# A change to a kernel

A Trainium2 kernel in raw Bass. Each change is traced through the code before it is run; then its result is given, and at the end why.

## The inputs

From the reference program:

~~~python
kernel_name = 'mk_metaformer_d1_conv_nchw256_r4_f57372'
_drawn_inputs = setup_inputs
def setup_inputs(seed: int=0):
    np.random.seed(seed)
    _w = jnp.asarray
    def _rec_inputs():
        import jax
        import jax.numpy as jnp
        _gk = jax.random.key(seed)
        x = -7.109e-05 + 0.9999 * jax.random.normal(jax.random.fold_in(_gk, 1), (16, 64, 32, 32), jnp.float32)
        return x
    x = _rec_inputs()
    def _L0_conv_setup():
        import jax, jax.numpy as jnp
        import numpy as np
        B, C, H, W_ = (16, 64, 32, 32)
        key = jax.random.key(seed)
        k1, k2 = jax.random.split(key)
        x = jax.random.normal(k1, (B, C, H, W_), dtype=jnp.float32)
        Wm = jax.random.normal(k2, (C, C), dtype=jnp.float32) * (1.0 / np.sqrt(C))
        b = jnp.zeros((C,), dtype=jnp.float32)
        return {'x': x, 'W': Wm, 'b': b}
    _L0_conv_all = _L0_conv_setup()
    _L0_conv_in = {k: v for k, v in _L0_conv_all.items() if k in ('W', 'b')}
    del _L0_conv_all
    def _L0_ffn_setup():
        import math
        import jax, jax.numpy as jnp
        import numpy as np
        CAPACITY_FACTOR = 1.25
        key = jax.random.key(seed)
        ks = jax.random.split(key, 5)
        B, L, D, F, E = (8, 2048, 64, 256, 8)
        h = jax.random.normal(ks[0], (B, L, D), dtype=jnp.float32)
        gate_w = jax.random.normal(ks[1], (D, E), dtype=jnp.float32) * 0.02
        gate_b = jnp.zeros((E,), dtype=jnp.float32)
        w1 = jax.random.normal(ks[2], (E, D, F), dtype=jnp.float32) * (1.0 / math.sqrt(D))
        b1 = jnp.zeros((E, F), dtype=jnp.float32)
        w2 = jax.random.normal(ks[3], (E, F, D), dtype=jnp.float32) * (1.0 / math.sqrt(F))
        b2 = jnp.zeros((E, D), dtype=jnp.float32)
        return {'h': h, 'gate_w': gate_w, 'gate_b': gate_b, 'w1': w1, 'b1': b1, 'w2': w2, 'b2': b2}
    _L0_ffn_all = _L0_ffn_setup()
    _L0_ffn_in = {k: v for k, v in _L0_ffn_all.items() if k in ('gate_w', 'gate_b', 'w1', 'b1', 'w2', 'b2')}
    del _L0_ffn_all
    return {'x': x, 'L0_conv_W': _L0_conv_in['W'], 'L0_conv_b': _L0_conv_in['b'], 'L0_ffn_gate_w': _L0_ffn_in['gate_w'], 'L0_ffn_gate_b': _L0_ffn_in['gate_b'], 'L0_ffn_w1': _L0_ffn_in['w1'], 'L0_ffn_b1': _L0_ffn_in['b1'], 'L0_ffn_w2': _L0_ffn_in['w2'], 'L0_ffn_b2': _L0_ffn_in['b2']}
def setup_inputs(seed=0):
    import zlib
    import numpy as np
    out = dict(_drawn_inputs(seed))
    spreads = {'L0_conv_b': (0.0, 0.529),
     'L0_ffn_gate_b': (0.0, 0.1),
     'L0_ffn_b1': (0.0, 0.8),
     'L0_ffn_b2': (0.0, 0.8)}
    factors = {}
    for name, (base, spread) in spreads.items():
        noise = np.random.default_rng([zlib.crc32(name.encode()), seed]).standard_normal(out[name].shape)
        drawn = base * np.exp(spread * noise) if base else spread * noise
        out[name] = jnp.asarray(drawn.astype(out[name].dtype))
    for name, factor in factors.items():
        out[name] = (out[name] * factor).astype(out[name].dtype)
    return out
~~~

## The kernel

This version passes the check below. Parts that the changes do not touch are left out, as marked.

~~~python
import concourse.bass as bass
from concourse import mybir
from contextlib import ExitStack
NB, C, HW = 16, 64, 1024
P = 128
NG = NB // 2
TT = HW // P
S = 2 * TT
E, F = 8, 256
NTOK = NB * HW
CAP = -(-NTOK * 5 // (4 * E))
SLOTS = E * CAP
ROW = C + 2
ST = CAP // P
UT = 4
NU = ST // UT
YB = 5
WP = 3 * F
SIDE = 32
RSQRT_SEED = float(0x5F3759DF)
class Group:
    def __init__(self, loop, offset):
        self.g = 2 * loop + offset
        self.u = offset % 2
        self.half = loop + offset // 2
class Turn:
    def __init__(self, loop, offset, front=True, back=True, ahead=True):
        self.i = 2 * loop + offset
        self.front = Group(loop, offset) if front else None
        self.back = Group(loop, offset - 1) if back else None
        self.ahead = Group(loop, offset + 1) if ahead else None
def unit_at(k, local):
    k, local = k + local // (2 * NU), local % (2 * NU)
    return k, local, 2 * NU * k + local, 2 * k + local // NU, local // NU, local % NU, local % 2
def build(nc, x, conv_w, conv_b, gate_w, gate_b, w1, b1, w2, b2, const, dft, out):
    fp32, bf16, u32, i32 = mybir.dt.float32, mybir.dt.bfloat16, mybir.dt.uint32, mybir.dt.int32
    ALU, ACT, AX = mybir.AluOpType, mybir.ActivationFunctionType, mybir.AxisListType
    slot_rows = nc.dram_tensor("slot_rows", (SLOTS, ROW), fp32, kind="Internal").ap()
    token_out = nc.dram_tensor("token_out", (NTOK, C), fp32, kind="Internal").ap()
    w_parts = nc.dram_tensor("w_parts", (E, P, WP), bf16, kind="Internal").ap()
    b_parts = nc.dram_tensor("b_parts", (3, E, C), bf16, kind="Internal").ap()
    x_rows = x.rearrange("b c h w -> (b c) (h w)")
    out_rows = out.rearrange("b c h w -> (b c) (h w)")
    with ExitStack() as ctx:
        def sb(name, shape, dt=fp32):
            return ctx.enter_context(nc.sbuf_tensor(name, shape, dt))
        def ps(name, shape):
            return ctx.enter_context(nc.psum_tensor(name, shape, fp32))
        def sem(name):
            return ctx.enter_context(nc.semaphore(name))
# ... lines 51 to 56 left out
        ident, centre, before, ones, dft_rows, own_q, scan_keep, e_less_8, token_of = views
# ... lines 58 to 77 left out
        ones3 = sb("ones3", [3, P], bf16)
        ident_b = sb("ident_b", [P, P], bf16)
        empty_row = sb("empty_row", [P, ST, ROW])
        zero_row = sb("zero_row", [P, S, C])
# ... lines 82 to 85 left out
        x1 = sb("x1", [P, S, C])
        x1_all = sb("x1_all", [P, NG, HW])
        x1T = sb("x1T", [P, HW])
        sq2 = sb("sq2", [P, S, C])
# ... lines 90 to 101 left out
        cf_exp = sb("cf_exp", [C, 2])
        cf_den = sb("cf_den", [C, 2])
        cf_col = sb("cf_col", [C, 2])
        sf_all = sb("sf_all", [P, 2, 4, TT])
        sf = sb("sf", [P, S])
        lg = sb("lg", [P, 2, E, TT])
        lgb = sb("lgb", [P, 2, E, TT])
        top = sb("top", [P, S])
        below = sb("below", [P, 2, E, TT])
        cand = sb("cand", [P, 2, E, TT])
        expo = sb("expo", [P, 2, E, TT])
        den = sb("den", [P, S])
        pick = sb("pick", [P, S])
        hot = sb("hot", [P, 2, E, TT])
        run = sb("run", [P, 2, E, TT])
        carry = sb("carry", [P, E])
        start = sb("start", [P, 2, E])
        place = sb("place", [P, 2, E, TT])
        own = sb("own", [P, 2, E, TT])
        rank = sb("rank", [P, S])
        slot_f = sb("slot_f", [P, S])
        over = sb("over", [P, S])
        token_f = sb("token_f", [P, S])
        rows = [sb(f"rows{i}", [P, S, ROW]) for i in range(2)]
        slots = [sb(f"slots{i}", [P, S], u32) for i in range(2)]
        slot_in = [sb(f"slot_in{i}", [P, ST, ROW]) for i in range(2)]
        x_split = [sb(f"x_split{i}", [P, ST, 3, C], bf16) for i in range(2)]
        x_rest = sb("x_rest", [P, ST, C])
        meta = [sb(f"meta{i}", [P, ST, 2]) for i in range(2)]
        xT = [sb(f"xT{i}", [P, 2, 4 * P], bf16) for i in range(2)]
        hid = [sb(f"hid{i}", [P, 2, 4 * P]) for i in range(2)]
        bad = sb("bad", [P, UT, C])
        neg = sb("neg", [P, UT, C])
        pos = sb("pos", [P, UT, C])
        edge = sb("edge", [P, UT, C])
        edge_free = sb("edge_free", [P, 1])
        pool_zero = sb("pool_zero", [P, 1])
        pool_tick = sb("pool_tick", [P, 1])
        ys = [sb(f"ys{i}", [P, UT, C]) for i in range(YB)]
        y_in = [x_in[i][:].rearrange("p (h t c) -> p h t c", h=2, t=TT) for i in range(2)]
        total = [sq1, xn]
        o_sb = [tile[:].rearrange("p s c -> p (s c)") for tile in (mix, sq2)]
        psX = ps("psX", [P, HW])
        psC = ps("psC", [P, HW])
        psD = ps("psD", [P, HW])
        psT = ps("psT", [P, 512])
        psM = ps("psM", [P, 512])
        psTb = psT[:].bitcast(bf16)
        p_freq = psT[0:4 * S, 0:2 * P]
        p_col = psT[0:C, 256:258]
        p_z = psT[0:C, 258:260]
        p_cf = psT[:, 0:P]
        p_sf = psM[:, 0:C]
        p_log = psM[:, P:2 * P]
        p_base = psD[:, 512:512 + 2 * E]
        p_sum = psD[:, 512 + 2 * E:512 + 3 * E]
        centre_in = sem("centre_in")
        const_in = sem("const_in")
        gw_zero = sem("gw_zero")
        zero_set = sem("zero_set")
        eps_set = sem("eps_set")
        ones_set = sem("ones_set")
        pool_ticked = sem("pool_ticked")
        weights_in = sem("weights_in")
        big_in = sem("big_in")
        setup_mm = sem("setup_mm")
        setup_done = sem("setup_done")
        empty_set = sem("empty_set")
        slot_init = sem("slot_init")
        token_init = sem("token_init")
        x_loaded = [sem(f"x_loaded{i}") for i in range(2)]
        x_centred = sem("x_centred")
        x_turned = sem("x_turned")
        squared1 = sem("squared1")
        squared2 = sem("squared2")
        xn_done = sem("xn_done")
        mean_done = sem("mean_done")
        col_mm = sem("col_mm")
        col_done = sem("col_done")
        freq_mm = sem("freq_mm")
        freq_done = sem("freq_done")
        cf_mm = sem("cf_mm")
        cf_exp_done = sem("cf_exp_done")
        sf_mm = sem("sf_mm")
        sf_read = sem("sf_read")
        cf_col_done = sem("cf_col_done")
        colb_done = sem("colb_done")
        cf_read = sem("cf_read")
        squares_summed = [sem(f"squares_summed{i}") for i in range(2)]
        log_done = [sem(f"log_done{i}") for i in range(2)]
        root_done = [sem(f"root_done{i}") for i in range(2)]
        mean_split = sem("mean_split")
        x1_done = sem("x1_done")
        x1_kept = sem("x1_kept")
        x1_turned = sem("x1_turned")
        x1T_done = sem("x1T_done")
        x1_centred = sem("x1_centred")
        logits_mm = sem("logits_mm")
        logits_read = sem("logits_read")
        below_done = sem("below_done")
        exp_done = sem("exp_done")
        numbered = sem("numbered")
        run_done = sem("run_done")
        base_mm = sem("base_mm")
        base_read = sem("base_read")
        rows_done = sem("rows_done")
        slots_done = sem("slots_done")
        rows_out = [sem(f"rows_out{i}") for i in range(2)]
        dve_step = sem("dve_step")
        first_slots = sem("first_slots")
        slot_loaded = [sem(f"slot_loaded{i}") for i in range(2)]
        w_loaded = [sem(f"w_loaded{i}") for i in range(2)]
        parts_done = sem("parts_done")
        parts_left = sem("parts_left")
        parts_kept = sem("parts_kept")
        x_part1 = sem("x_part1")
        x_left = sem("x_left")
        x_part2 = sem("x_part2")
        x_part3 = sem("x_part3")
        meta_done = sem("meta_done")
        b1_done = sem("b1_done")
        slots_turned = sem("slots_turned")
        xT_done = sem("xT_done")
        hid_mm = sem("hid_mm")
        hid_done = sem("hid_done")
        y_mm = sem("y_mm")
        y_read = sem("y_read")
        y_done = sem("y_done")
        y_out = [sem(f"y_out{i}") for i in range(YB)]
        y_loaded = [sem(f"y_loaded{i}") for i in range(2)]
        total_done = sem("total_done")
        out_turned = sem("out_turned")
        out_copied = sem("out_copied")
        stored = [sem(f"stored{i}") for i in range(2)]
        N_CONST = 2 * 16
        N_WEIGHTS = 6 * 16
        N_BIG = 3 * 16
        N_SETUP = 4
        FIRST_STEPS = 7
        TURN_STEPS = 25
        LAST_STEPS = 18
        SET_STEPS = 4
        A_STEPS = SET_STEPS + FIRST_STEPS + (NG - 1) * TURN_STEPS - 1 + LAST_STEPS
        def wait_past(engine, semaphore, value):
            if not isinstance(value, int) or value > 0:
                engine.wait_ge(semaphore, value)
        def each_turn(engine, body):
            body(Turn(0, 0, back=False))
            body(Turn(0, 1))
            body(Turn(0, 2))
            with engine.Fori(1, NG // 2 - 1) as k:
                for o in range(2):
                    body(Turn(k, 1 + o))
            body(Turn(0, NG - 1, ahead=False))
            body(Turn(0, NG, front=False, ahead=False))
        def each_pair(engine, body):
            body(0, False)
            with engine.Fori(1, E // 2 - 1) as k:
                body(k, False)
            body(E // 2 - 1, True)
        FIRST, OTHERS = slice(0, UT), slice(UT, ST)
        def pieces(k, u, cols):
            return 2 * k + u + (1 if cols.stop == UT else 2)
        block = ctx.enter_context(nc.Block())
        @block.sync
        def _(sp):
            sp.dma_start(kc[:, 0:2 * P], const[:, 0:2 * P]).then_inc(centre_in, 16)
            sp.dma_start(x_in[0][:], x_rows[0:P, :]).then_inc(x_loaded[0], 16)
            sp.dma_start(kc[:, 2 * P:], const[:, 2 * P:]).then_inc(const_in, 16)
            sp.dma_start(dft_cols[:], dft.rearrange("k (a n) -> k a n", a=2)).then_inc(const_in, 16)
            sp.dma_start(gb8[:], gate_b.partition_broadcast(P)).then_inc(weights_in, 16)
            sp.dma_start(cw[:], conv_w).then_inc(weights_in, 16)
            sp.dma_start(cb[:], conv_b.rearrange("(a n) -> a n", a=1)).then_inc(weights_in, 16)
# ... lines 275 to 283 left out
            def load_x(k, u):
                sp.wait_ge(x_turned, 2 * k + u + 1)
                sp.dma_start(x_in[u][:], x_rows[bass.ds((2 * k + u + 2) * P, P), :]).then_inc(x_loaded[u], 16)
            for u in range(2):
                load_x(0, u)
            for g in range(NG):
                sp.dma_start(token_out[g * S * P:(g + 1) * S * P, :].rearrange("(p j) c -> p j c", p=P),
                             zero_row[:]).then_inc(token_init, 16)
            for h in range(2):
                sp.dma_start(w1_all[h * C:(h + 1) * C, :, :], w1.rearrange("e d f -> d e f")).then_inc(big_in, 16)
            sp.dma_start(b2_all[:], b2).then_inc(big_in, 16)
            with sp.Fori(1, NG // 2 - 1) as k:
                for u in range(2):
                    load_x(k, u)
# ... lines 298 to 301 left out
            def load_slots(k, u):
                sp.dma_start(slot_in[u][:], slot_rows[bass.ds((2 * k + u) * CAP, CAP), :]
                             .rearrange("(p j) c -> p j c", p=P)).then_inc(slot_loaded[u], 16)
            def load_weights(k, u):
                e = 2 * k + u
                sp.dma_start(wp[u][:], w_parts[bass.ds(e, 1), :, :].rearrange("a p n -> (a p) n")).then_inc(w_loaded[u], 16)
                sp.dma_start(bp[u][:], b_parts[:, bass.ds(e, 1), :].rearrange("p a n -> p (a n)")).then_inc(w_loaded[u], 16)
                sp.dma_start(w2_in[u][:], w2[bass.ds(e, 1), :, :].rearrange("a (h f) c -> f (a h) c", h=2)).then_inc(w_loaded[u], 16)
# ... lines 310 to 312 left out
            for u in range(2):
                sp.wait_ge(rows_out[u], NG // 2 * S * 16)
            first = slot_rows[0:CAP, :].rearrange("(p j) c -> p j c", p=P)
            sp.dma_start(slot_in[0][:, 0:UT, :], first[:, 0:UT, :]).then_inc(first_slots, 16)
# ... lines 317 to 321 left out
                    load_slots(k + 1, u)
                    sp.wait_ge(y_mm, (2 * k + u + 1) * NU)
                    load_weights(k + 1, u)
            def load_y(g, u):
                sp.dma_start(y_in[u], token_out[bass.ds(g * S * P, S * P), :]
                             .rearrange("(h p t) c -> p h t c", h=2, p=P)).then_inc(y_loaded[u], 16)
            for b in range(YB):
                sp.wait_ge(y_out[b], E * UT * 16)
            for u in range(2):
                load_y(u, u)
            with sp.Fori(0, NG // 2 - 1) as k:
                for u in range(2):
                    sp.wait_ge(total_done, 2 * k + u + 1)
                    load_y(2 * k + u + 2, u)
            for u in range(2):
                sp.wait_ge(stored[u], NG // 2 * 16)
        @block.gpsimd
        def _(pool):
            pool.wait_ge(zero_set, 1)
            pool.wait_ge(slot_init, E * 16)
            def tick():
                nc.gpsimd.tensor_tensor(pool_tick[:], pool_zero[:], pool_zero[:], ALU.add).then_inc(pool_ticked, 1)
            def dispatch(T):
                G = T.back
                if G is None:
                    return
                wait_past(pool, pool_ticked, G.g)
                pool.wait_ge(slots_done, G.g + 1)
                pool.wait_ge(rows_done, G.g + 1)
                pool.wait_ge(numbered, G.g + 1)
                tick()
                for s in range(S):
                    pool.indirect_dma_start(
                        out=slot_rows, out_offset=bass.IndirectOffsetOnAxis(ap=slots[G.u][:, s:s + 1], axis=0),
                        in_=rows[G.u][:, s, :], in_offset=None,
                        bounds_check=SLOTS - 1, oob_is_err=False).then_inc(rows_out[G.u], 16)
            each_turn(pool, dispatch)
            pool.wait_ge(token_init, NG * 16)
            with pool.Fori(0, E // 2) as k:
                for local in range(2 * NU):
                    u, j = local // NU, local % NU
                    pool.wait_ge(pool_ticked, 2 * NU * k + local + NG)
                    pool.wait_ge(y_done, 2 * NU * k + local + 1)
                    tick()
                    ids = meta[u][:].bitcast(u32)
                    for i in range(UT):
                        n = UT * j + i
                        pool.indirect_dma_start(
                            out=token_out, out_offset=bass.IndirectOffsetOnAxis(ap=ids[:, n, 1:2], axis=0),
                            in_=ys[local % YB][:, i, :], in_offset=None,
                            bounds_check=NTOK - 1, oob_is_err=False).then_inc(y_out[local % YB], 16)
        @block.scalar
        def _(act):
            act.preload_act_table_set("natural_log_exp_and_others")
            def square_ahead(G):
                act.wait_ge(x_centred, G.g + 1)
                wait_past(act, squares_summed[0], G.g)
                nc.scalar.activation(sq1[:].rearrange("p s c -> p (s c)"), psC[:], ACT.Square).then_inc(squared1, 1)
            def rough_root(G, norm):
                act.wait_ge(squares_summed[norm], G.g + 1)
                nc.scalar.activation(logvar[norm][:], squares[norm][:], ACT.Ln, bias=eps[norm][:, 0:1],
                                     scale=1.0 / C).then_inc(log_done[norm], 1)
                act.wait_ge(log_done[norm], G.g + 1)
                nc.scalar.activation(root[norm][:], logvar[norm][:], ACT.Exp, scale=-0.5).then_inc(root_done[norm], 1)
            def a_turn(T):
                i = T.i
                if T.front:
                    act.wait_ge(col_mm, i + 1)
                    nc.scalar.copy(col[:], p_col).then_inc(col_done, 1)
                if T.back:
                    rough_root(T.back, 1)
                if T.front:
                    act.wait_ge(freq_mm, i + 1)
                    nc.scalar.copy(row_freq[:], p_freq).then_inc(freq_done, 1)
                    nc.scalar.activation(cf_exp[:], p_z, ACT.Exp, bias=ncb[:, 0:1], scale=-1.0).then_inc(cf_exp_done, 1)
                    act.wait_ge(cf_col_done, i + 1)
                    nc.scalar.copy(colb[:], cf_col[:].unsqueeze(2).to_broadcast([C, 2, P])).then_inc(colb_done, 1)
                if T.back:
                    act.wait_ge(below_done, i)
# ... lines 401 to 403 left out
                for half in range(2):
                    if T.front:
                        act.wait_ge(x1_turned, 2 * i + half + 1)
                        nc.scalar.copy(x1T[:, 512 * half:512 * (half + 1)], psT[:]).then_inc(x1T_done, 1)
                    if T.ahead and half == 0:
                        rough_root(T.ahead, 0)
                if T.front:
# ... lines 411 to 425 left out
            each_turn(act, a_turn)
            act.wait_ge(big_in, N_BIG)
            w1p = wp_all[:].rearrange("p e (a f) -> p e a f", a=3)
            nc.scalar.copy(w1p[:, :, 0, :], w1_all[:])
            nc.scalar.copy(w1p[C:P, :, 2, :], w1_all[C:P, :, :])
            nc.scalar.copy(bp_all[:, 0, :], b2_all[:]).then_inc(parts_done, 1)
            act.wait_ge(parts_left, 2)
            nc.scalar.copy(w1p[:, :, 1, :], w1_all[:])
            nc.scalar.copy(bp_all[:, 1, :], b2_all[:]).then_inc(parts_done, 1)
            def split_slots(k, u, part, cols=slice(0, ST)):
                if part == 1:
                    if cols.stop == UT:
                        act.wait_ge(first_slots, 16)
                    else:
                        act.wait_ge(slot_loaded[u], 16 * (k + 1))
                    wait_past(act, slots_turned, (2 * k + u - 1) * NU)
                    nc.scalar.copy(x_split[u][:, cols, 1, :], slot_in[u][:, cols, 0:C]).then_inc(x_part1, 1)
                else:
                    act.wait_ge(x_left, pieces(k, u, cols))
                    nc.scalar.copy(x_split[u][:, cols, 0, :], x_rest[:, cols, :]).then_inc(x_part2, 1)
            def take_turned(k, local):
                k, local, n, e, u, j, w = unit_at(k, local)
                act.wait_ge(slots_turned, n + 1)
                wait_past(act, hid_mm, n - 1)
                nc.scalar.copy(xT[w][:].rearrange("p a n -> p (a n)"), psTb).then_inc(xT_done, 1)
            def relu(k, local):
                k, local, n, e, u, j, w = unit_at(k, local)
                if j == 0:
                    act.wait_ge(b1_done, e + 1)
                act.wait_ge(hid_mm, n + 1)
                wait_past(act, y_mm, n - 1)
                for half in range(2):
                    last = nc.scalar.activation(hid[w][:, half, :], (psX, psC)[w][:, 512 * half:512 * (half + 1)],
                                                ACT.Relu, bias=b1_in[u][:, half:half + 1])
                last.then_inc(hid_done, 1)
            for part in (1, 2):
                split_slots(0, 0, part, FIRST)
            for part in (1, 2):
                split_slots(0, 0, part, OTHERS)
            take_turned(0, 0)
            take_turned(0, 1)
            relu(0, 0)
            def pair(k, last):
                for local in range(2 * NU):
                    if not last or local + 1 < 2 * NU:
                        relu(k, local + 1)
                    if not last or local + 2 < 2 * NU:
                        take_turned(k, local + 2)
                    nk, nu = (k, 1) if local < NU else (k + 1, 0)
                    if local % NU in (0, 1) and not (last and local >= NU):
                        split_slots(nk, nu, 1 + local % NU)
            each_pair(act, pair)
            def c_group(G):
                act.wait_ge(out_turned, G.g + 1)
                nc.scalar.copy(o_sb[G.u].rearrange("q (p t) -> q t p", t=TT),
                               (psX, psC)[G.u][:].rearrange("q (t p) -> q t p", t=TT)).then_inc(out_copied, 1)
                act.wait_ge(out_copied, G.g + 1)
                act.dma_start(out_rows[bass.ds(G.g * P, P), :], o_sb[G.u]).then_inc(stored[G.u], 16)
            for g in range(2):
                c_group(Group(0, g))
            with act.Fori(1, NG // 2) as k:
                for o in range(2):
                    act.wait_ge(stored[o], k * 16)
                    c_group(Group(k, o))
        @block.vector
        def _(dve):
            nc.vector.memset(gw[:], 0.0).then_inc(gw_zero, 1)
            for norm, value in enumerate((1e-6, 1e-5)):
                nc.vector.memset(eps[norm][:], value).then_inc(eps_set, 1)
            nc.vector.memset(zero_row[:], 0.0).then_inc(empty_set, 1)
            nc.vector.memset(empty_row[:], 1.0).then_inc(empty_set, 1)
            nc.vector.memset(pool_zero[:], 0.0).then_inc(zero_set, 1)
            nc.vector.memset(carry[:], 0.0).then_inc(dve_step, 1)
            dve.wait_ge(weights_in, N_WEIGHTS)
            nc.vector.tensor_copy(gb[:], gb8[:].unsqueeze(1).unsqueeze(3).to_broadcast([P, 2, E, TT])).then_inc(dve_step, 1)
            dve.wait_ge(const_in, N_CONST)
            nc.vector.tensor_copy(token_f[:], token_of).then_inc(dve_step, 1)
            nc.vector.memset(ones3[:], 1.0).then_inc(ones_set, 1)
            nc.vector.tensor_copy(ident_b[:], ident).then_inc(ones_set, 1)
            dve.wait_ge(dve_step, SET_STEPS - 1)
            class Steps:
                def __init__(self, base):
                    self.base, self.n = base, 0
                def done(self, instruction):
                    instruction.then_inc(dve_step, 1)
                    self.n += 1
                    return self.n
                def wait(self, n):
                    dve.wait_ge(dve_step, self.base + n)
            def sum_squares(st, i, norm, eps_value):
                nc.vector.tensor_reduce(squares[norm][:], (sq1, sq2)[norm][:], AX.X, ALU.add).then_inc(
                    squares_summed[norm], 1)
                dve.wait_ge(squares_summed[norm], i + 1)
                return st.done(nc.vector.tensor_scalar(variance[norm][:], squares[norm][:], 1.0 / C, eps_value,
                                                       ALU.mult, ALU.add))
            def newton_step(st, i, norm):
                y, q = root[norm][:], newton[norm][:]
                dve.wait_ge(root_done[norm], i + 1)
                st.wait(st.done(nc.vector.tensor_tensor(q, y, y, ALU.mult)))
                st.wait(st.done(nc.vector.scalar_tensor_tensor(q, q, -0.5, variance[norm][:], ALU.mult, ALU.mult)))
                st.wait(st.done(nc.vector.scalar_tensor_tensor(rstd[norm][:], q, 1.5, y, ALU.add, ALU.mult)))
            def over_c(tile):
                return tile.unsqueeze(2).to_broadcast([P, S, C])
            def thc(tile):
                return tile.rearrange("p (t h) c -> p t h c", h=2)
            def ht_e(tile):
                return tile[:].rearrange("p h e t -> p h t e")
            def th(tile):
                return tile[:].rearrange("p (t h) -> p h t", h=2)
            def over_e(tile):
                return th(tile).unsqueeze(2).to_broadcast([P, 2, E, TT])
            def a_turn(T):
                if isinstance(T.i, int) and T.i == 0:
                    st = Steps(SET_STEPS)
                else:
                    st = Steps(SET_STEPS + FIRST_STEPS + TURN_STEPS * (T.i - 1) - (0 if T.front else 1))
                i = T.i
                if T.front:
# ... lines 544 to 548 left out
                    dve.wait_ge(mean_done, i + 1)
                    nc.vector.tensor_tensor(mean_q[:], mean_n[:].unsqueeze(1).to_broadcast([P, 4, S]),
                                            own_q.unsqueeze(2).to_broadcast([P, 4, S]), ALU.mult).then_inc(mean_split, 1)
                if T.back:
                    dve.wait_ge(squared2, 2 * i)
                    sum_squares(st, i - 1, 1, 1e-5)
                if T.back:
                    u = T.back.u
                    newton_step(st, i - 1, 1)
                    wait_past(dve, rows_out[u], T.back.half * S * 16)
                    nc.vector.tensor_tensor(rows[u][:, :, 0:C], psD[:].rearrange("p (s c) -> p s c", c=C),
                                            over_c(rstd[1][:]), ALU.mult).then_inc(rows_done, 1)
                    dve.wait_ge(logits_mm, i)
                    nc.vector.tensor_tensor(
                        lg[:].rearrange("p h e t -> p t h e"), p_log.rearrange("p (t h e) -> p t h e", t=TT, h=2),
                        rstd[1][:].rearrange("p (t h) -> p t h", h=2).unsqueeze(3).to_broadcast([P, TT, 2, E]),
                        ALU.mult).then_inc(logits_read, 1)
                    nc.vector.tensor_copy(rows[u][:].bitcast(u32)[:, :, C + 1], token_f[:]).then_inc(numbered, 1)
# ... lines 567 to 589 left out
                if T.front:
                    dve.wait_ge(sf_mm, i + 1)
                    nc.vector.tensor_tensor(
                        sf_all[:], p_sf.rearrange("p (h q t) -> p h q t", h=2, q=4),
                        own_q.unsqueeze(1).unsqueeze(3).to_broadcast([P, 2, 4, TT]), ALU.mult).then_inc(sf_read, 1)
                    dve.wait_ge(sf_read, i + 1)
                    st.wait(st.done(nc.vector.tensor_reduce(th(sf), sf_all[:].rearrange("p h q t -> p h t q"),
                                                            AX.X, ALU.add)))
                    dve.wait_ge(cf_mm, i + 1)
                    nc.vector.tensor_tensor(
                        thc(mix[:]), p_cf.rearrange("p (h c) -> p h c", h=2).unsqueeze(1).to_broadcast([P, TT, 2, C]),
                        thc(over_c(sf[:])), ALU.add).then_inc(cf_read, 1)
                    dve.wait_ge(cf_read, i + 1)
                    mixed = st.done(nc.vector.tensor_tensor(mix[:], mix[:], xn[:], ALU.mult))
                if T.front:
                    st.wait(mixed)
                    dve.wait_ge(x_turned, i + 1)
                    wait_past(dve, x1_kept, i)
                    nc.vector.tensor_tensor(x1[:], mix[:], psX[:].rearrange("p (s c) -> p s c", c=C),
                                            ALU.add).then_inc(x1_done, 1)
                if T.ahead:
                    dve.wait_ge(squared1, i + 2)
                    sum_squares(st, i + 1, 0, 1e-6)
                if T.back:
                    dve.wait_ge(base_mm, i)
                    st.wait(st.done(nc.vector.tensor_tensor(
                        start[:], p_base.rearrange("p (h e) -> p h e", h=2),
                        carry[:].unsqueeze(1).to_broadcast([P, 2, E]), ALU.add)))
                    nc.vector.tensor_tensor(carry[:], carry[:], p_sum, ALU.add).then_inc(base_read, 1)
                    st.wait(st.done(nc.vector.tensor_tensor(
                        place[:], run[:], start[:].unsqueeze(3).to_broadcast([P, 2, E, TT]), ALU.add)))
                    st.wait(st.done(nc.vector.tensor_tensor(own[:], place[:], hot[:], ALU.mult)))
                    st.wait(st.done(nc.vector.tensor_reduce(th(rank), ht_e(own), AX.X, ALU.add)))
# ... lines 623 to 644 left out
            nc.vector.tensor_tensor(bp_all[:, 2, :], b2_all[:], bp_all[:, 1, :], ALU.subtract).then_inc(parts_left, 1)
            def split_slots(k, u, part, cols=slice(0, ST)):
                if part == 1:
                    dve.wait_ge(x_part1, pieces(k, u, cols))
                    wait_past(dve, x_part3, pieces(k, u, cols) - 1)
                    nc.vector.tensor_tensor(x_rest[:, cols, :], slot_in[u][:, cols, 0:C], x_split[u][:, cols, 1, :],
                                            ALU.subtract).then_inc(x_left, 1)
                else:
                    dve.wait_ge(x_part2, pieces(k, u, cols))
                    nc.vector.tensor_tensor(x_split[u][:, cols, 2, :], x_rest[:, cols, :], x_split[u][:, cols, 0, :],
                                            ALU.subtract).then_inc(x_part3, 1)
            def note(k, u):
                e = 2 * k + u
                dve.wait_ge(slot_loaded[u], 16 * (k + 1))
                for b in range(YB):
                    wait_past(dve, y_out[b], (e - 1) * UT * 16)
                nc.vector.tensor_copy(meta[u][:], slot_in[u][:, :, C:C + 2]).then_inc(meta_done, 1)
            def bias_ahead(k, u):
                nc.vector.tensor_copy(b1_in[u][:], b1_cols[:, bass.ds((2 * k + u) * 2, 2)]).then_inc(b1_done, 1)
            def scaled(k, local, st):
                k, local, n, e, u, j, w = unit_at(k, local)
                b = local % YB
                y = ys[b]
                dve.wait_ge(y_mm, n + 1)
                dve.wait_ge(meta_done, e + 1)
                wait_past(dve, y_out[b], e * UT * 16)
                nc.vector.tensor_tensor(
                    y[:], psD[:, 512 * w:512 * w + UT * C].rearrange("p (i c) -> p i c", c=C),
                    meta[u][:, UT * j:UT * (j + 1), 0:1].to_broadcast([P, UT, C]), ALU.mult).then_inc(y_read, 1)
            def guard(k, local, st):
                k, local, n, e, u, j, w = unit_at(k, local)
                y = ys[local % YB]
                dve.wait_ge(y_read, n + 1)
                nc.vector.tensor_scalar(bad[:], y[:], 0.0, 0.0, ALU.mult, ALU.not_equal)
                nc.vector.tensor_scalar(neg[:], y[:], 0.0, -1e4, ALU.is_lt, ALU.mult)
                st.wait(st.done(nc.vector.tensor_scalar(pos[:], y[:], 0.0, 1e4, ALU.is_gt, ALU.mult)))
                st.wait(st.done(nc.vector.tensor_tensor(edge[:], neg[:], pos[:], ALU.add)))
            def replace(k, local):
                k, local, n, e, u, j, w = unit_at(k, local)
                flat = "p i c -> p (i c)"
                nc.vector.copy_predicated(ys[local % YB][:].rearrange(flat), bad[:].bitcast(u32).rearrange(flat),
                                          edge[:].rearrange(flat)).then_inc(y_done, 1)
            for cols in (FIRST, OTHERS):
                for part in (1, 2):
                    split_slots(0, 0, part, cols)
            bias_ahead(0, 0)
            note(0, 0)
            def pair(k, last):
                for local in range(2 * NU):
                    st = Steps(A_STEPS + 2 * (2 * NU * k + local))
                    scaled(k, local, st)
                    guard(k, local, st)
                    nk, nu = (k, 1) if local < NU else (k + 1, 0)
                    ahead = not (last and local >= NU)
                    if ahead and local % NU in (0, 1):
                        split_slots(nk, nu, 1 + local % NU)
                    else:
                        nc.vector.memset(edge_free[:], 0.0)
                    replace(k, local)
                    if ahead and local % NU == 0:
                        bias_ahead(nk, nu)
                    if ahead and local % NU == 4:
                        note(nk, nu)
            each_pair(dve, pair)
            def c_group(G):
                dve.wait_ge(y_loaded[G.u], 16 * (G.half + 1))
                wait_past(dve, out_turned, G.g - 1)
                nc.vector.tensor_tensor(
                    total[G.u][:].rearrange("p (t h) c -> p h t c", h=2),
                    x1_all[:, bass.ds(G.g, 1), :].rearrange("p a (t h c) -> p (a h) t c", t=TT, h=2),
                    y_in[G.u], ALU.add).then_inc(total_done, 1)
            for g in range(2):
                dve.wait_ge(y_loaded[g], 16)
                nc.vector.tensor_tensor(
                    total[g][:].rearrange("p (t h) c -> p h t c", h=2),
                    x1_all[:, g, :].rearrange("p (t h c) -> p h t c", t=TT, h=2),
                    y_in[g], ALU.add).then_inc(total_done, 1)
            with dve.Fori(1, NG // 2) as k:
                for o in range(2):
                    c_group(Group(k, o))
        @block.tensor
        def _(pe):
            def pixels(G):
                return x_in[G.u][:].rearrange("q (p t) -> q t p", t=TT)
            def centre_ahead(G, half):
                if half == 0:
                    pe.wait_ge(x_loaded[G.u], 16 * (G.half + 1))
                    wait_past(pe, xn_done, G.g)
                for t in range(half * TT // 2, (half + 1) * TT // 2):
                    last = nc.tensor.matmul(psC[:, t * P:(t + 1) * P], pixels(G)[:, t, :], centre, start=True, stop=True)
                if half == 1:
                    last.then_inc(x_centred, 1)
            def a_turn(T):
                i = T.i
                if T.front:
                    pe.wait_ge(xn_done, i + 1)
                    wait_past(pe, x1T_done, 2 * i)
                    for h in range(2):
                        last = nc.tensor.matmul(p_col[:, h:h + 1], xn[0:1, h, :], ones[0:1, 0:1], start=True, stop=True)
                    last.then_inc(col_mm, 1)
                if T.back:
                    pe.wait_ge(sf_read, i)
                    for t in range(TT):
                        last = nc.tensor.matmul(p_log[:, t * 2 * E:(t + 1) * 2 * E], x1T[:, t * P:(t + 1) * P], cgw[:],
                                                start=True, stop=True)
                    last.then_inc(logits_mm, 1)
                if T.ahead:
                    centre_ahead(T.ahead, 0)
                if T.front:
                    pe.wait_ge(mean_split, i + 1)
                    pe.wait_ge(col_done, i + 1)
                    nc.tensor.matmul(p_freq, mean_q[:].rearrange("p q s -> p (q s)"), dft_rows, start=True, stop=True)
                    nc.tensor.matmul(p_z, cwT[:], col[:], start=True, stop=True).then_inc(freq_mm, 1)
                if T.ahead:
                    centre_ahead(T.ahead, 1)
                if T.front:
                    wait_past(pe, x1_done, i)
                    for t in range(TT):
                        last = nc.tensor.transpose(psX[:, t * P:(t + 1) * P], pixels(T.front)[:, t, :], ident)
                    last.then_inc(x_turned, 1)
                    pe.wait_ge(freq_done, i + 1)
                    wait_past(pe, logits_read, i)
                    for a in range(2):
                        last = nc.tensor.matmul(p_sf, row_freq[:, a * P:(a + 1) * P], dft_cols[:, a, :],
                                                start=(a == 0), stop=(a == 1))
                    last.then_inc(sf_mm, 1)
                    pe.wait_ge(colb_done, i + 1)
                    for h in range(2):
                        last = nc.tensor.matmul(p_cf[:, h * C:(h + 1) * C], colb[:, h, :], ident[0:C, 0:C],
                                                start=True, stop=True)
                    last.then_inc(cf_mm, 1)
                if T.back:
                    pe.wait_ge(run_done, i)
                    pe.wait_ge(rows_done, i)
                    counts = run[:].rearrange("p h e t -> p (h e) t")[:, :, TT - 1]
                    nc.tensor.matmul(p_base[:, 0:E], before, counts[:, 0:E], start=True, stop=True)
                    nc.tensor.matmul(p_base[:, E:], before, counts[:, E:], start=True, stop=False)
                    nc.tensor.matmul(p_base[:, E:], ones, counts[:, 0:E], start=False, stop=True)
                    nc.tensor.matmul(p_sum, ones, counts[:, 0:E], start=True, stop=False)
                    nc.tensor.matmul(p_sum, ones, counts[:, E:], start=False, stop=True).then_inc(base_mm, 1)
                if T.front:
                    pe.wait_ge(x1_done, i + 1)
                    def turn_half(half):
                        for a in range(TT // 2):
                            t = half * TT // 2 + a
                            last = nc.tensor.transpose(psT[:, a * P:(a + 1) * P],
                                                       x1[:, 2 * t:2 * t + 2, :].rearrange("p s c -> p (s c)"), ident)
                        last.then_inc(x1_turned, 1)
                    def centre_half(half):
                        for t in range(half * TT // 2, (half + 1) * TT // 2):
                            last = nc.tensor.matmul(psD[:, t * P:(t + 1) * P], x1T[:, t * P:(t + 1) * P], centre,
                                                    start=True, stop=True)
                        last.then_inc(x1_centred, 1)
                    turn_half(0)
# ... lines 799 to 808 left out
            pe.wait_ge(weights_in, N_WEIGHTS)
            nc.tensor.matmul(psM[:, 0:2 * E], centre, gw[:], start=True, stop=True).then_inc(setup_mm, 1)
            nc.tensor.transpose(psM[0:C, 64:64 + C], cw[:], ident[0:C, 0:C]).then_inc(setup_mm, 1)
            nc.tensor.matmul(psM[0:C, 128:129], cb[:], ones[0:1, 0:1], start=True, stop=True).then_inc(setup_mm, 1)
            nc.tensor.transpose(psM[:, 256:256 + 2 * E], b1_rows[:], ident[0:2 * E, 0:2 * E]).then_inc(setup_mm, 1)
            pe.wait_ge(setup_done, N_SETUP)
            each_turn(pe, a_turn)
            def turn(k, local):
                k, local, n, e, u, j, w = unit_at(k, local)
                if isinstance(n, int) and n == 0:
                    pe.wait_ge(x_part3, 1)
                elif isinstance(n, int) and n == 1:
                    pe.wait_ge(x_part3, 2)
                elif j == 0:
                    pe.wait_ge(x_part3, e + 2)
                wait_past(pe, xT_done, n)
                for kind in range(2):
                    for i in range(UT):
                        at = 512 * kind + P * i
                        last = nc.tensor.transpose(psTb[:, at:at + P],
                                                   x_split[u][:, UT * j + i, kind:kind + 2, :]
                                                   .rearrange("p a c -> p (a c)"), ident_b[:])
                last.then_inc(slots_turned, 1)
            def up(k, local):
                k, local, n, e, u, j, w = unit_at(k, local)
                if j == 0:
                    pe.wait_ge(w_loaded[u], 48 * (k + 1))
                pe.wait_ge(xT_done, n + 1)
                wait_past(pe, hid_done, n - 1)
                for half in range(2):
                    for part in range(3):
                        at = F * part + P * half
                        last = nc.tensor.matmul((psX, psC)[w][:, 512 * half:512 * (half + 1)], wp[u][:, at:at + P],
                                                xT[w][:, part // 2, :], start=(part == 0), stop=(part == 2))
                last.then_inc(hid_mm, 1)
            def down(k, local):
                k, local, n, e, u, j, w = unit_at(k, local)
                pe.wait_ge(hid_done, n + 1)
                wait_past(pe, y_read, n - 1)
                for i in range(UT):
                    o = psD[:, 512 * w + C * i:512 * w + C * (i + 1)]
                    nc.tensor.matmul(o, ones3[:], bp[u][:], start=True, stop=False)
                    for half in range(2):
                        last = nc.tensor.matmul(o, hid[w][:, half, P * i:P * (i + 1)], w2_in[u][:, half, :],
                                                start=False, stop=(half == 1))
                last.then_inc(y_mm, 1)
            pe.wait_ge(ones_set, 2)
            turn(0, 0)
            turn(0, 1)
            up(0, 0)
            def pair(k, last):
                for local in range(2 * NU):
                    if not last or local + 1 < 2 * NU:
                        up(k, local + 1)
                    if not last or local + 2 < 2 * NU:
                        turn(k, local + 2)
                    down(k, local)
            each_pair(pe, pair)
            def c_group(G):
                pe.wait_ge(total_done, G.g + 1)
                for t in range(TT):
                    last = nc.tensor.transpose((psX, psC)[G.u][:, t * P:(t + 1) * P],
                                               total[G.u][:, 2 * t:2 * t + 2, :].rearrange("p s c -> p (s c)"), ident)
                last.then_inc(out_turned, 1)
            for g in range(2):
                c_group(Group(0, g))
            with pe.Fori(1, NG // 2) as k:
                for o in range(2):
                    pe.wait_ge(out_copied, 2 * k + o - 1)
                    c_group(Group(k, o))
_INS = ["x", "L0_conv_W", "L0_conv_b", "L0_ffn_gate_w", "L0_ffn_gate_b", "L0_ffn_w1", "L0_ffn_b1", "L0_ffn_w2",
        "L0_ffn_b2"]
def constants():
    import numpy as np
    p = np.arange(P)
    ident = np.eye(P)
    same_half = (p[:, None] // C == p[None, :] // C)
    centre = ident - same_half / C
    before = (p[:, None] < p[None, :]).astype(float)
    ones = np.ones((P, P))
    i, q = p // 4, p % 4
    turns = 2 * np.pi / SIDE
    angle = turns * np.outer(i, i)
    rows = np.stack([np.cos(angle), np.sin(angle)], 1) / C
    own_q = (q[:, None] == np.arange(4)[None, :]).astype(float)
    keep = np.broadcast_to(np.arange(TT) != 0, (2 * E, TT)).reshape(1, -1).repeat(P, 0).astype(float)
    e_less_8 = np.broadcast_to((np.arange(E) - E)[None, :, None], (2, E, TT)).reshape(1, -1).repeat(P, 0)
    t, h = np.arange(S) // 2, np.arange(S) % 2
    token = TT * p[:, None] + t[None, :] + HW * h[None, :]
    const = np.concatenate([ident, centre, before, ones, rows.reshape(P, -1), own_q, keep, e_less_8, token], 1)
# ... lines 899 to 905 left out
def kernel(**inputs):
# ... lines 907 to 913 left out
    for name, a in [(n, inputs[n]) for n in _INS] + [("const", const), ("dft", dft)]:
        a = _np.ascontiguousarray(a)
        arrays[f"in_{name}_dram"] = a
        args.append(nc.dram_tensor(f"in_{name}_dram", a.shape, _mybir.dt.from_np(a.dtype), kind="ExternalInput").ap())
    args.append(nc.dram_tensor("out_dram", (NB, C, 32, 32), _mybir.dt.float32, kind="ExternalOutput").ap())
# ... lines 919 to 922 left out
~~~

## The check

Each version is built for the chip and then run in the instruction-level simulator with its race detector on. The run must end, and the outputs must be finite and agree with the reference within bounds. A version can fail by a data race, a semaphore race, a deadlock, NaN or inf, wrong values, a read of memory that it has not written, or a refusal by the build. The simulator fills memory that was never written with NaN and refuses most reads of bytes that still belong to an earlier tile.

## Change 1, to the kernel above

~~~diff
--- before.py
+++ after.py
@@ -234,6 +234,7 @@
         out_copied = sem("out_copied")
         stored = [sem(f"stored{i}") for i in range(2)]
         N_CONST = 2 * 16
+        WARM = 16
         N_WEIGHTS = 6 * 16
         N_BIG = 3 * 16
         N_SETUP = 4
@@ -460,11 +461,11 @@
                 last.then_inc(hid_done, 1)
             for part in (1, 2):
                 split_slots(0, 0, part, FIRST)
-            for part in (1, 2):
-                split_slots(0, 0, part, OTHERS)
             take_turned(0, 0)
+            split_slots(0, 0, 1, OTHERS)
+            relu(0, 0)
+            split_slots(0, 0, 2, OTHERS)
             take_turned(0, 1)
-            relu(0, 0)
             def pair(k, last):
                 for local in range(2 * NU):
                     if not last or local + 1 < 2 * NU:
@@ -853,11 +854,20 @@
                                                 start=False, stop=(half == 1))
                 last.then_inc(y_mm, 1)
             pe.wait_ge(ones_set, 2)
+            pe.wait_ge(rows_out[1], (NG // 2 * S - 4) * 16)
+            for _ in range(WARM):
+                nc.tensor.matmul(psX[:, 0:4 * P], ident_b[:], ident_b[:].unsqueeze(1).to_broadcast([P, 4, P]),
+                                 start=True, stop=True)
             turn(0, 0)
+            up(0, 0)
             turn(0, 1)
-            up(0, 0)
             def pair(k, last):
                 for local in range(2 * NU):
+                    if isinstance(k, int) and k == 0 and local == 0:
+                        down(0, 0)
+                        up(0, 1)
+                        turn(0, 2)
+                        continue
                     if not last or local + 1 < 2 * NU:
                         up(k, local + 1)
                     if not last or local + 2 < 2 * NU:
~~~

### Trace

1. The hunks, in order.
 - Hunk 1 adds the constant `WARM = 16`.
 - Hunk 2 (scalar) changes the opening of the expert phase. The old order was split 1 and 2 FIRST, split 1 and 2 OTHERS, `take_turned(0, 0)`, `take_turned(0, 1)`, `relu(0, 0)`. The new order is split 1 and 2 FIRST, `take_turned(0, 0)`, split 1 OTHERS, `relu(0, 0)`, split 2 OTHERS, `take_turned(0, 1)`. It touches x_part1, x_part2, slots_turned, xT_done, hid_mm, b1_done and hid_done.
 - Hunk 3 (tensor) adds a wait on `rows_out[1]` and 16 matmuls into `psX[:, 0:512]`. It moves `up(0, 0)` before `turn(0, 1)`, and for k == 0, local == 0 runs `down(0, 0)`, `up(0, 1)`, `turn(0, 2)`.
 - The vector and gpsimd blocks are untouched.

2. Constants. NTOK = 16384, CAP = 2560, ST = 20, UT = 4, NU = 5, NG = 8, S = 16. `pieces(0, 0, FIRST)` = 1. `pieces(0, 0, OTHERS)` has cols.stop = 20, so it is 2.

3. The new wait: `(NG // 2 * S - 4) * 16` = (64 - 4) * 16 = 960. The pool issues 16 scatters per odd group, each `.then_inc(rows_out[G.u], 16)`, over 4 groups, for 1024 in total. So 960 is reachable. Could it close a cycle? The last odd group is g = 7, dispatched after slots_done, rows_done and numbered reach 8. Those come from DVE's back turn 8, whose PE inputs (`logits_mm`, `base_mm`) are issued in PE's own turn 8, before this wait. No cycle arises here.

4. Is 960 met by one definite set of increments? The 16 scatters of group 7 start from 768 and can all be in flight together; 960 is 12 of those 16. The Trainium skill's DMA page says that an intermediate value does not tell which transfers have landed when DMAs in flight share a semaphore. Printed waits on this semaphore elsewhere use whole groups (`T.back.half * S * 16`) or the total. The warm matmuls read only `ident_b`, so no data rests on the wait, but it is ambiguous in form. It remains a possible semaphore complaint, dependent on how the checker treats one pool queue.

5. Warm matmuls: operands. `ident_b` is bf16 [128, 128], written by DVE with the second `ones_set`, and `pe.wait_ge(ones_set, 2)` precedes. The moving operand has 4 * 128 = 512 columns, and the output is 512 fp32, 2048 bytes, exactly bank 0 of psX. The output is two-dimensional and the moving operand three-dimensional with a zero step. The free counts match at 512. The page's limits of 512 columns and one bank are kept.

6. Warm matmuls: hazards on psX. The last reader in the first phase is DVE's `nc.vector.tensor_tensor(x1[:], mix[:], psX[:]...)`, which increments x1_done. PE in turn 7 executed `pe.wait_ge(x1_done, i + 1)`, which is 8. Turn 8 has no front, so no later psX access. The following psX write is PE's own `up(0, 0)` with start=True, after the warm ones in matmul order. Closed by that x1_done wait.

7. PE opening. `turn(0, 0)` has n = 0: waits `x_part3` >= 1, makes slots_turned 1. `up(0, 0)` waits w_loaded[0] 48 and xT_done >= 1, makes hid_mm 1. `turn(0, 1)` has n = 1: waits x_part3 >= 2 and `wait_past(pe, xT_done, n)` = 1. Then `down(0, 0)` waits hid_done >= 1, `up(0, 1)` waits xT_done >= 2, and `turn(0, 2)` waits xT_done 2. Afterwards local = 1 proceeds as before. `down(0, 0)` needs relu(0, 0), which ACT now issues before the second take, so PE and ACT agree as a pair.

8. ACT opening with values. Split 1 FIRST gives x_part1 = 1. Split 2 FIRST waits x_left >= 1 and gives x_part2 = 1. `take_turned(0, 0)` waits slots_turned >= 1 and gives xT_done = 1. Split 1 OTHERS waits slot_loaded[0] >= 16; its slots_turned target is -5, so skipped; x_part1 = 2. Then `relu(0, 0)` has j = 0, e = 0 and so issues `act.wait_ge(b1_done, e + 1)`, that is b1_done >= 1. Who raises b1_done, and when?

9. The raiser is DVE's `bias_ahead`, the only printed place with `.then_inc(b1_done, 1)`. DVE's opening is unchanged:
 - `for cols in (FIRST, OTHERS): for part in (1, 2): split_slots(0, 0, part, cols)`
 - then `bias_ahead(0, 0)`, then `note(0, 0)`.
 By hand: FIRST 1 waits x_part1 >= 1, giving x_left = 1. FIRST 2 waits x_part2 >= 1, giving x_part3 = 1. OTHERS 1 waits x_part1 >= 2 and x_part3 >= 1, giving x_left = 2. OTHERS 2 runs `dve.wait_ge(x_part2, pieces(k, u, cols))`, that is x_part2 >= 2.

10. The second x_part2 increment is ACT's `split_slots(0, 0, 2, OTHERS)`, now placed after `relu(0, 0)`. So ACT stands at b1_done >= 1 with x_part2 = 1. DVE stands at x_part2 >= 2 with b1_done = 0. Each engine's stream is in order, so neither passes. In the earlier order ACT issued OTHERS 2 before relu, so DVE reached `bias_ahead(0, 0)` in time.

11. Can an omitted line release it? DVE lines 623 to 644 are left out and lie before these; they are unchanged, and `bias_ahead` is defined later. If b1_done had been raised there, the counts e + 1 in `relu` would be one ahead throughout; nothing printed suggests it. The cycle rests on printed lines.

12. The rest stalls too. PE finishes `up(0, 0)`, hid_mm = 1, then waits x_part3 >= 2 in `turn(0, 1)`, which DVE never reaches. The pool waits y_done >= 1. The first expert phase never delivers a token.

13. Weighing. The ACT and DVE cycle holds on every schedule: b1_done needs x_part2 = 2, which needs relu(0, 0), which needs b1_done. The 960 wait is met earlier in time but is only a possible complaint, depending on how scatters on one queue are judged. The forecast is that the run stops in a deadlock at the start of the expert phase, with a semaphore race report as the lesser alternative.

Verdict before the run: it deadlocks (chance of passing: 3 in 100).

### Result

The version failed with a semaphore race.

~~~text
SemaphoreRace: PE (I-3111) waits for semaphore $156 rows_out1 >= 960, which can be met by Pool (I-538) (incremented it to 784), Pool (I-541) (incremented it to 800), Pool (I-544) (incremented it to 816), Pool (I-547) (incremented it to 832), Pool (I-550) (incremented it to 848), Pool (I-553) (incremented it to 864), Pool (I-556) (incremented it to 880), Pool (I-559) (incremented it to 896), Pool (I-562) (incremented it to 912), Pool (I-565) (incremented it to 928), Pool (I-568) (incremented it to 944), Pool (I-571) (incremented it to 960) and also by Pool (I-550) (incremented it to 848), Pool (I-553) (incremented it to 864), Pool (I-556) (incremented it to 880), Pool (I-559) (incremented it to 896), Pool (I-562) (incremented it to 912), Pool (I-565) (incremented it to 928), Pool (I-568) (incremented it to 944), Pool (I-571) (incremented it to 960), Pool (I-574) (incremented it to 976), P
~~~

## Trying a fix

Step 4 found it: PE's rows_out1 wait for 960 counts Pool's 784 to 960, 12 of group 7's 16 increments; the printed alternative reaches 976 before the message is cut. Waiting for all 1024 is definite. Steps 8 to 10's hidden deadlock needs bias_ahead(0, 0) earlier.

~~~diff
--- before.py
+++ after.py
@@ -686,8 +686,8 @@
                 nc.vector.copy_predicated(ys[local % YB][:].rearrange(flat), bad[:].bitcast(u32).rearrange(flat),
                                           edge[:].rearrange(flat)).then_inc(y_done, 1)
+            bias_ahead(0, 0)
             for cols in (FIRST, OTHERS):
                 for part in (1, 2):
                     split_slots(0, 0, part, cols)
-            bias_ahead(0, 0)
             note(0, 0)
             def pair(k, last):
@@ -855,5 +855,5 @@
                 last.then_inc(y_mm, 1)
             pe.wait_ge(ones_set, 2)
-            pe.wait_ge(rows_out[1], (NG // 2 * S - 4) * 16)
+            pe.wait_ge(rows_out[1], NG // 2 * S * 16)
             for _ in range(WARM):
                 nc.tensor.matmul(psX[:, 0:4 * P], ident_b[:], ident_b[:].unsqueeze(1).to_broadcast([P, 4, P]),
~~~

All 64 odd-group scatters give 1024, so no uncounted increment can meet PE's wait. b1_done reaches 1 before DVE waits for x_part2, so relu(0, 0) passes and ACT can issue the second part. b1_cols was likely written and ordered during setup, long before this point. The remaining risk is a left-out order of SP loads or of that write; the printed opening otherwise closes on every engine. Chance of passing: 88 in 100.

The patched version passed the check.

The pass confirms that 1024 is definite for `rows_out[1]` and that the opening runs to its end. The deadlock was never reported and neither hunk ran alone, so neither is proven by itself; the patched version was not run on a chip. The patch cures both faults and keeps the change, but PE's warm matmuls give up starting four increments earlier. `bias_ahead(0, 0)` did not have to move: `split_slots(0, 0, 2, OTHERS)` before `relu(0, 0)` on ACT also breaks the cycle. That `b1_cols` was ready rests on left-out lines.

## Why change 1 failed

By the checker's rule an increment that a wait did not count is safe when ordered after the wait or after the counted increments. Group 7's scatters have neither order, and the Trainium skill's DMA page orders nothing across engines. Before the change the printed waits on `rows_out` took whole groups. The warm matmuls read only `ident_b`, so for this fault only the checker objects; on a chip their start would merely vary.

The trace in hindsight. Step 4 reached the reported fault but left it as a "possible semaphore complaint, dependent on how the checker treats one pool queue". It cited the DMA page on shared semaphores and did not apply the same page's statement that nothing orders DMAs across the 16 engines. The printed pool loop has no wait between its scatters, so the ambiguity is present on every schedule.

Step 13 noted that the wait is met earlier, yet ranked the deadlock first. ACT reaches `relu(0, 0)` only after `take_turned(0, 0)`, which needs PE's `turn(0, 0)`, and that comes after the wait. The earlier fault should have led.

The cycle in steps 8 to 10 stands by the code, though no run reported it. The patched version does not have it, since `bias_ahead(0, 0)` now precedes the four splits. On a chip that cycle would hang.

To carry over. Rank it by where the engine meets it against any later deadlock.
